# A change to a kernel

A Trainium2 kernel in raw Bass. Each change is traced through the code before it is run; then its result is given, and at the end why.

## The inputs

From the reference program:

~~~python
kernel_name = 'mk_xattn_ffn_d2_seqx_r2_54a787'
~~~

The reference program's inputs, by name, type and shape:

~~~text
x: float32 [2, 2048, 512]
ctx_1024: float32 [2, 128, 512]
itok_BxS_0_511: int32 [2, 2048]
L0_xattn_Wq: float32 [512, 512]
L0_xattn_Wkv: float32 [1024, 512]
L0_xattn_Wo: float32 [512, 512]
L0_ffn_rhs: float32 [512, 512]
L1_xattn_in_proj_weight: float32 [1536, 512]
L1_xattn_in_proj_bias: float32 [1536]
L1_xattn_out_w: float32 [512, 512]
L1_xattn_out_b: float32 [512]
L1_ffn_w_switch: float32 [512, 8]
L1_ffn_b_switch: float32 [8]
L1_ffn_w1: float32 [8, 512, 2048]
L1_ffn_b1: float32 [8, 2048]
L1_ffn_w2: float32 [8, 2048, 512]
L1_ffn_b2: float32 [8, 512]
~~~

## The kernel

This version passes the check below. Parts that the changes do not touch are left out, as marked.

~~~python
import numpy as np
import concourse.bass as bass
from concourse import mybir
from contextlib import ExitStack
P = 128
B, S, D = 2, 2048, 512
T = B * S
KEYS = 128
H, HD = 16, 32
KC = D // P
HPC = H // KC
SUP = 512
NSUB = SUP // P
NSUP = T // SUP
NSUP_B = NSUP // B
NT = T // P
E, F = 8, 2048
CAP = T // 2 // E
RT = CAP // P
# ... lines 20 to 22 left out
ROW = D + 4
# ... lines 24 to 30 left out
NS = 2 * NSUP
RING = 6
def build(nc, x, ctxT, segT, seg, wq0, wkv0, wo0, rhs, wqkv1, bq1, bk1, bv1, wo1, bo1,
          wsw, bsw, w1, b1, w2, b2, out):
    fp32, bf16, f32r = mybir.dt.float32, mybir.dt.bfloat16, mybir.dt.float32r
    i32, u32 = mybir.dt.int32, mybir.dt.uint32
    ALU, ACT, AX = mybir.AluOpType, mybir.ActivationFunctionType, mybir.AxisListType
    x2_dram = nc.dram_tensor("x2_scratch", [T, D], fp32, kind="Internal").ap()
    slots_dram = nc.dram_tensor("slots_scratch", [E * CAP, ROW], fp32, kind="Internal").ap()
# ... lines 40 to 43 left out
    slot_tiles = slots_dram.rearrange("(n p) d -> n p d", p=P)
    ctx = ExitStack()
    with ctx:
# ... lines 47 to 50 left out
        def sb(name, shape, dt):
            return attn.enter_context(nc.sbuf_tensor(name, shape, dt))
        def sem(name):
            return ctx.enter_context(nc.semaphore(name))
# ... lines 55 to 70 left out
        inv = sb("inv", [P, SUP], fp32)
# ... lines 72 to 102 left out
        t_moments, t_mean_var = sb("t_moments", [P, NSUB, 6], fp32), sb("t_mean_var", [P, NSUB, 2], fp32)
        t_var_eps, t_rstd = sb("t_var_eps", [P, NSUB], fp32), sb("t_rstd", [P, NSUB], fp32)
# ... lines 105 to 115 left out
        pick = sb("pick", [P, E], fp32)
        logits, expl = sb("logits", [P, NSUB, E], fp32), sb("expl", [P, NSUB, E], fp32)
        top8, top_at = sb("top8", [P, NSUB, 8], fp32), sb("top_at", [P, NSUB, 8], u32)
        route, psum_e, pmax, scale_t = (sb("route", [P, NSUB], fp32), sb("psum_e", [P, NSUB], fp32),
                                        sb("pmax", [P, NSUB], fp32), sb("scale_t", [P, NSUB], fp32))
        lane8 = sb("lane8", [P, E], fp32)
        onehot = sb("onehot", [P, NSUB, E], bf16)
# ... lines 123 to 129 stand in the diff
        bv_sb = rscale
        bo_sb = zrow[:, 0:D]
        wk_stage = (probs[:, :, :], xn[:, :, :])
# ... lines 133 to 138 left out
        LAST = NS - 1
        def raw_of(s, m):
            if s == LAST and m >= KC // 2:
                return c_raw_last[:, m - KC // 2, :]
            return c_raw[:, (KC * s + m) % RING, :]
        def c_of(s):
            return (c_full, cT_hi, cT_lo) if s < LAST else (c_full_last, qT_lo, qT_hi)
        def xn_of(s):
            return probs if s == LAST - 1 else xn
        def xs_of(s):
            return xs0 if s < NSUP or (s - NSUP) % 2 else xs1
# ... lines 150 to 152 left out
        def mb(name, shape, dt):
            return moe.enter_context(nc.sbuf_tensor(name, shape, dt))
        NR = NU
        w1_raw = mb("w1_raw", [P, NR, KC, UF], fp32)
        w2_raw = mb("w2_raw", [P, NR, UC, D], fp32)
        w2_hi, w2_lo = mb("w2_hi", [P, 2, UC, D], f32r), mb("w2_lo", [P, 2, UC, D], f32r)
        tT_hi, tT_lo = mb("tT_hi", [P, KC, CAP], f32r), mb("tT_lo", [P, KC, CAP], f32r)
        hid = mb("hid", [P, 2, UC, CAP], fp32)
# ... lines 161 to 173 stand in the diff
        hT_bank, y_bank, tt_bank = (banks[0:2], banks[6:8]), banks[2:4], banks[4:6]
        def out_bank(s, j):
            return st_bank[0] if (s, j) in ((LAST - 1, 2), (LAST, 1), (LAST, 3)) else o_bank
        def rt_bank(s, j):
            if s >= LAST - 1:
                return st_bank[1 + j % 2]
            return (o_bank, pv_bank if s < LAST - 2 else q_bank)[j % 2]
        def log_bank(s):
            return o_bank if s < LAST - 2 else pv_bank if s == LAST - 1 else q_bank
        def counts(s):
# ... lines 184 to 189 stand in the diff
            return (st_bank[j], (pv_bank, q_bank, st_bank[2], st_bank[3])[j])[m == KC - 1]
        ld_w = {n: sem("ld_" + n) for n in
                ("ctx", "wk0", "wv0", "wk1", "wv1", "wq0", "wo0", "wq1", "wo1", "rhs", "small", "bv", "bo")}
        consts_ready, pool_step, dve_step = sem("consts_ready"), sem("pool_step"), sem("dve_step")
        bias_scaled, dve_consts, met = sem("bias_scaled"), sem("dve_consts"), sem("met")
# ... lines 195 to 210 left out
        st_done, exp_done = sem("st_done"), sem("exp_done")
        pv_done, craw_done, sum_done = sem("pv_done"), sem("craw_done"), sem("sum_done")
        inv_done, inv_store, invb_load = sem("inv_done"), sem("inv_store"), sem("invb_load")
        c_mul, c_hi_done, c_lo_done = sem("c_mul"), sem("c_hi_done"), sem("c_lo_done")
        o_done, res_done, xb_biased = sem("o_done"), sem("res_done"), sem("xb_biased")
# ... lines 216 to 220 left out
        rt_done, rt_evac, r_log, r_log_evac, r_lt, r_lt_evac = (
            sem("rt_done"), sem("rt_evac"), sem("r_log"), sem("r_log_evac"), sem("r_lt"), sem("r_lt_evac"))
        r_step, r_negtop, r_exp, r_hot, r_cum, r_place, r_slot, r_plain = (
            sem("r_step"), sem("r_negtop"), sem("r_exp"), sem("r_hot"), sem("r_cum"), sem("r_place"),
            sem("r_slot"), sem("r_plain"))
        plain_store, plain_late, slot_store = sem("plain_store"), sem("plain_late"), sem("slot_store")
        w_load = [[sem(f"w{n}_load{r}") for r in range(NR)] for n in (1, 2)]
# ... lines 228 to 235 stand in the diff
        SMALL = [(seg_col[:, :], segT), (bq_sb[:, :], bq1), (bk_sb[:, :], bk1),
                 (wsw_sb[:, :, 0:E], wsw.rearrange("(k p) n -> p k n", p=P)), (bsw_sb[0:E, :], bsw), (b1_sb[:, :], b1)]
# ... lines 238 to 240 left out
        SLOTS_ALL = 16 * NT
        def layer(s):
            return s // NSUP
# ... lines 244 to 253 left out
        def wait(e, s, v):
            if not isinstance(v, int) or v > 0:
                e.wait_ge(s, v)
        def wait_apart(e, s, v):
            wait(e, s, v)
            e.sem_inc(met, 1)
# ... lines 260 to 267 left out
        def _(sp):
            def load(dst, src, s):
                sp.dma_start(dst, src).then_inc(s, 16)
            def chunked(w):
                return w.rearrange("(k p) n -> p k n", p=P)
            def load_x(s, j, dst, sems):
                if layer(s) == 1:
                    sp.wait_ge(x2_store[j], 16 * (s - NSUP + 1))
                load(dst[:, j, :], (x_tiles, x2_tiles)[layer(s)][NSUB * (s % NSUP) + j, :, :], sems[j])
# ... lines 277 to 285 left out
            sp.wait_ge(consts_ready, 4)
            for dst, src in SMALL:
                load(dst, src, ld_w["small"])
            for j in range(NSUB):
                sp.wait_ge(xT_done, j + 1)
                load_x(1, j, xa, xa_load)
            load(wk_stage[1], chunked(wqkv1[:, D:2 * D]), ld_w["wk1"])
            load(wv_stage[1], chunked(wqkv1[:, 2 * D:3 * D]), ld_w["wv1"])
            load(bv_sb[:, :], bv1.to_broadcast([P, D]), ld_w["bv"])
            w1_u = w1.rearrange("e (k p) (u f) -> e u p k f", p=P, u=NU)
            w2_u = w2.rearrange("e (u c p) d -> e u p c d", p=P, u=NU)
# ... lines 297 to 303 stand in the diff
                    load(tok[:, r, :], slot_tiles[RT * e + r, :, :], tok_load)
                load(b2_sb[:, :], b2[bass.ds(e, 1), :].to_broadcast([P, D]), b2_load)
            def w1_load(e, u):
                load(w1_raw[:, u, :, :], w1_u[e, u, :, :, :], w_load[0][u])
            def w2_load(e, u):
                load(w2_raw[:, u, :, :], w2_u[e, u, :, :, :], w_load[1][u])
            def unit_loads(e, u):
                wait(sp, w_lo_done[0], NU * (e - 1) + u + 1)
                w1_load(e, u)
                wait(sp, w_lo_done[1], NU * (e - 1) + u + 1)
# ... lines 314 to 320 left out
                result_loads(e)
            def inverse_rows(s):
# ... lines 323 to 332 stand in the diff
            def bias_rows(s, j):
                sp.wait_ge(res_done, NSUB * (s - 1) + j + 1)
                load_x(s, j, xb, xb_load)
            def plain_rows(s, j):
                n = NSUB * (s - NSUP) + j
                sp.wait_ge(r_plain, n + 1)
                load(out_tiles[n, :, :], xn_of(s)[:, j, :], plain_store if s < LAST - 1 else plain_late)
            for i in range(-2, NS - 1):
                F, X, O, TT = i + 1, i + 2, i - 1, i - 2
# ... lines 342 to 344 left out
                if X > 1 and real(X):
                    for j in range(NSUB):
                        sp.wait_ge(xT_done, NSUB * (X - 1) + j + 1)
                        load_x(X, j, xa, xa_load)
                if 0 < X < NSUP:
                    sp.wait_ge(seg_clamped, X)
                    load_seg(X)
                if i == -1:
                    sp.wait_ge(wq_done, 1)
                    load(w_stage, chunked(wo0), ld_w["wo0"])
                if i == 0:
                    sp.wait_ge(wo_done, 1)
                    load(w_stage, chunked(rhs), ld_w["rhs"])
                if i == 3:
                    sp.wait_ge(rhs_done, KC)
                    load(w_stage, chunked(wqkv1[:, 0:D]), ld_w["wq1"])
                if i == 7:
                    sp.wait_ge(wq_done, 2)
                    load(w_stage, chunked(wo1), ld_w["wo1"])
                    sp.wait_ge(slot_zero, 16 * E * RT)
# ... lines 365 to 367 left out
                if i == 1:
                    sp.wait_ge(v_done, 2 * B)
                    for j in range(NSUB):
                        load_x(0, j, xb, xb_load)
                if real(TT):
                    bias_rows(O, NSUB - 1)
                    for j in range(NSUB):
                        n = NSUB * TT + j
                        if layer(TT) == 0:
                            sp.wait_ge(x2_done, n + 1)
# ... lines 378 to 383 left out
                if 2 <= i < 6:
                    sp.wait_ge(zrow_done, 1)
                    for n in range(NSUB * (i - 2), NSUB * (i - 1)):
                        load(slot_tiles[n, :, :], zrow[:, :], slot_zero)
            inverse_rows(LAST - 1)
# ... lines 389 to 395 stand in the diff
                plain_rows(LAST - 2, j)
            sp.wait_ge(q_done, KC * NS)
            for u in range(NU):
                if u == NU // 2:
                    sp.wait_ge(c_mul, KC * NS)
# ... lines 401 to 403 left out
            sp.wait_ge(st_done, HPC * KC * NS)
            sp.wait_ge(pv_done, KC * NS)
            for u in range(NU):
                w2_load(0, u)
            for j in range(NSUB):
                plain_rows(LAST, j)
            sp.wait_ge(slot_store, SLOTS_ALL)
            sp.wait_ge(plain_store, PLAIN_ALL)
            sp.wait_ge(plain_late, LATE_ALL)
            rows_load(0)
            expert(0, True, units=False)
            with sp.Fori(1, E - 1) as e:
                expert(e, True)
            expert(E - 1, False)
        @block.gpsimd
        def _(pool):
            g_ = nc.gpsimd
            steps = [0]
            def step(ins):
                steps[0] += 1
                ins.then_inc(pool_step, 1)
                pool.wait_ge(pool_step, steps[0])
            def sets(s):
# ... lines 427 to 431 left out
                g_.tensor_scalar(seg_f[:, :], seg_f[:, :], set_add[:, 0:1], set_inv[:, 0:1],
                                 ALU.add, ALU.mult).then_inc(seg_step, 1)
                pool.wait_ge(seg_step, 3 * s + 1)
                g_.tensor_scalar(seg_n[:, :], seg_f[:, :], MAGIC, -MAGIC, ALU.add, ALU.add).then_inc(seg_step, 1)
                pool.wait_ge(seg_step, 3 * s + 2)
                g_.tensor_tensor(seg_f[:, :], seg_f[:, :], seg_n[:, :], ALU.subtract).then_inc(seg_step, 1)
                pool.wait_ge(seg_step, 3 * s + 3)
                wait(pool, st_done, HPC * KC * (s - 1))
                g_.tensor_scalar(q_sets[:, s % 2, :], seg_f[:, :], set_top[:, 0:1], 1.0,
                                 ALU.is_lt, ALU.mult).then_inc(sets_done, 1)
            def inverse_root(ve, mv, r, ready, count, mid, mid_count, done):
                wait_apart(pool, ready, count)
                g_.tensor_scalar(ve, mv, EPS, 0.0, ALU.add, ALU.add).then_inc(mid, 1)
                pool.wait_ge(mid, mid_count)
                n = ve.shape[1]
                g_.tensor_tensor(r, ve, eps_half[:, 0:n], ALU.pow).then_inc(done, 1)
# ... lines 448 to 451 left out
            g_.affine_select(out=ident[:, :], in_=ident[:, :], compare_op=ALU.not_equal, fill=1.0,
                             base=0, pattern=[[-1, P]], channel_multiplier=1).then_inc(consts_ready, 1)
# ... lines 454 to 456 left out
            g_.iota(set_num[:, :], pattern=[[0, 1]], base=0, channel_multiplier=1,
                    allow_small_or_imprecise_dtypes=True).then_inc(consts_ready, 1)
            g_.memset(wsw_sb[:, :, :], 0.0).then_inc(consts_ready, 1)
            g_.memset(bsw_sb[:, :], 0.0).then_inc(consts_ready, 1)
# ... lines 461 to 466 left out
            for g in range(HPC):
                step(g_.affine_select(out=picks, in_=picks,
                                      compare_op=ALU.not_equal, fill=1.0, base=-HD * g,
                                      pattern=[[-1, KC], [0, KEYS]], channel_multiplier=1))
                for r in (KC, KC + 1):
                    step(g_.affine_select(out=picks[:, :, KEYS - 1:KEYS], in_=picks[:, :, KEYS - 1:KEYS],
                                          compare_op=ALU.not_equal, fill=1.0, base=-(HD * g + r),
                                          pattern=[[0, KC], [0, 1]], channel_multiplier=1))
            step(g_.tensor_copy(kaux[:, :, :], picks))
            g_.memset(negm[:, :, :, :], 0.0).then_inc(consts_ready, 1)
# ... lines 477 to 484 left out
            g_.affine_select(out=upto[:, :], in_=upto[:, :], compare_op=ALU.is_ge, fill=0.0,
                             base=0, pattern=[[1, P]], channel_multiplier=-1).then_inc(consts_ready, 1)
            step(g_.memset(zrow[:, :], 0.0))
            g_.iota(zrow[:, D:D + 1].bitcast(i32), pattern=[[0, 1]], base=NOWHERE,
                    channel_multiplier=0).then_inc(zrow_done, 1)
            g_.memset(carry[:, :], 0.0)
            g_.memset(onesb[:, :], 1.0)
            g_.iota(lane8[:, :], pattern=[[1, E]], base=0, channel_multiplier=0,
                    allow_small_or_imprecise_dtypes=True)
# ... lines 494 to 499 stand in the diff
                                      base=-HD * k, pattern=[[-1, E]], channel_multiplier=1))
            pool.sem_inc(consts_ready, 1)
            def ln_columns(s):
                wait(pool, m_done, s)
                pool.wait_ge(dve_consts, 2)
                for c, part in enumerate((ln_hi[:, :].bitcast(fp32), ln_lo[:, :])):
                    g_.tensor_copy(negm[:, :, :, KC + c],
                                   part[:, NSUB * s:NSUB * (s + 1)].unsqueeze(2).to_broadcast([P, NSUB, HPC]))\
                        .then_inc(ln_col, 1)
            def add_residual(s, j):
                pool.wait_ge(f_deq, NSUB * s + j + 1)
                g_.tensor_tensor(xs0[:, j, 0:D], xs0[:, j, 0:D], xn[:, j, :], ALU.add).then_inc(x2_done, 1)
            def bias_xb(s, j):
                pool.wait_ge(xb_load[j], 16 * (s + 1))
                if s == NSUP and j == 0:
                    pool.wait_ge(ld_w["bo"], 16)
                g_.tensor_tensor(xb[:, j, :], xb[:, j, :], bo_sb, ALU.add).then_inc(xb_biased, 1)
            def scatter_rows(s):
                wait_apart(pool, r_slot, s - NSUP + 1)
                if s == NSUP:
# ... lines 520 to 526 stand in the diff
                mid = real(i)
                int8_tail = real(TT) and layer(TT) == 0
                if i == -2:
                    continue
                if real(TT):
                    tail_root(TT, 1)
                if real(O) and layer(O) == 1:
                    for j in range(NSUB):
                        bias_xb(O, j)
# ... lines 536 to 542 left out
                if F == NSUP:
                    pool.wait_ge(m_done, NSUP)
                    g_.memset(negm[:, :, :, KC:KC + 2], 0.0).then_inc(ln_col, 1)
# ... lines 546 to 551 left out
            tail_root(LAST - 2, 1)
            for j in range(NSUB):
                bias_xb(LAST - 1, j)
# ... lines 555 to 582 stand in the diff
        @block.scalar
        def _(act):
            a = nc.scalar
            def k_high(L, m):
                act.wait_ge(k_done, KC * L + m + 1)
                src = (st_bank[2], st_bank[3], pv_bank, o_bank)[m] if L == 0 else o_bank
# ... lines 589 to 593 left out
            def exps(s, m):
                for g in range(HPC):
                    act.wait_ge(st_done, HPC * (KC * s + m) + g + 1)
                    if g == 0:
                        wait(act, sum_done, KC * s + m)
                    a.activation(probs[:, g, :], st_bank[g][:, :], ACT.Exp).then_inc(exp_done, 1)
            def q_high(s, m):
                act.wait_ge(q_done, KC * s + m + 1)
                wait(act, st_done, HPC * (KC * (s - 1) + m + 1))
# ... lines 603 to 607 left out
            def c_copy(s, m):
                n = KC * s + m
                act.wait_ge(pv_done, n + 1)
                if s == LAST and m >= KC // 2:
                    act.wait_ge(q_done, KC * NS)
                else:
                    wait(act, c_mul, n + 1 - RING)
                if n < RING:
                    act.wait_ge(v_done, B)
                a.activation(raw_of(s, m), pv_bank[:, :], ACT.Copy).then_inc(craw_done, 1)
            def c_high(s, m):
                act.wait_ge(c_mul, KC * s + m + 1)
                if s < LAST:
                    wait(act, o_done, NSUB * s)
                else:
                    act.wait_ge(st_done, HPC * KC * NS)
                full, hi, lo = c_of(s)
                a.activation(hi[:, m, :], full[:, m, :], ACT.Copy).then_inc(c_hi_done, 1)
# ... lines 626 to 636 left out
            def aux_copy(s):
                act.wait_ge(m_done, s + 1)
                wait(act, st_done, HPC * KC * s)
                a.activation(aux[:, :], st_bank[3][:, :], ACT.Copy).then_inc(aux_done, 1)
            def tail_norm(s, j):
# ... lines 642 to 644 left out
                elif s == LAST - 1:
                    act.wait_ge(sum_done, KC * NS)
# ... lines 647 to 698 left out
            for i in range(-2, NS - 1):
                F, X, O, TT = i + 1, i + 2, i - 1, i - 2
# ... lines 701 to 832 left out
            def hidden(e, u):
                c = NU * e + u
                wait(act, e_hlo, c - 1)
                for f in range(UC):
                    if f % 2 == 0:
                        act.wait_ge(e_h, RT * c + f // 2 + 1)
                    a.activation(hid[:, u % 2, f, :], hT_bank[u % 2][f // 2][:, CAP * (f % 2):CAP * (f % 2 + 1)], ACT.Relu,
                                 bias=b1_sb[:, bass.ds(c * UC + f, 1)]).then_inc(e_relu, 1)
# ... lines 841 to 849 left out
            act.wait_ge(sum_done, KC * NS)
            act.wait_ge(o_done, NSUB * NS)
            w2_high(0, 0)
            act.wait_ge(plain_store, PLAIN_ALL)
            act.wait_ge(plain_late, LATE_ALL)
            act.wait_ge(slot_store, 16 * NT)
            w1_high(0, 0)
            rows_high(0)
            w1_high(0, 1)
            hidden(0, 0)
            w2_high(0, 1)
            def expert(e, more):
                for u in range(NU):
                    one, two = ahead(e, u, 1, more), ahead(e, u, 2, more)
                    if more and u == NU - 2:
                        rows_high(e + 1)
                    if two:
# ... lines 867 to 876 left out
        def _(dve):
            v = nc.vector
            steps = [0]
            def step(ins):
                steps[0] += 1
                ins.then_inc(dve_step, 1)
                dve.wait_ge(dve_step, steps[0])
            def aggregate(n_rows, mom, mv, s1, s2, n):
                for j in range(n_rows):
                    wait_apart(dve, s1, n_rows * n + j + 1)
                    v.bn_aggr(mv[:, j, :], mom[:, j, :]).then_inc(s2, 1)
            def x_stat(s):
                for j in range(NSUB):
                    dve.wait_ge(xa_load[j], 16 * (s + 1))
                    v.bn_stats(moments[:, j, :], xa[:, j, :]).then_inc(x_stats, 1)
                aggregate(NSUB, moments, mean_var, x_stats, x_aggr, s)
            def x_shifts(s):
                dve.wait_ge(x_rstd, s + 1)
                v.scalar_tensor_tensor(shift[:, :], mean_var[:, :, 0], -1.0, rstd[:, :],
                                       ALU.mult, ALU.mult).then_inc(x_shift, 1)
            def k_low(L, m):
# ... lines 898 to 901 left out
                if L == 0:
                    v.tensor_tensor(kT_lo[:, L, :, m, :], src, hi, ALU.subtract).then_inc(k_lo_done, 1)
                else:
                    v.scalar_tensor_tensor(kT_lo[:, L, :, m, :], src, bk_sb[:, m:m + 1], hi,
                                           ALU.add, ALU.subtract).then_inc(k_lo_done, 1)
            def v_copy(L, b):
# ... lines 908 to 910 left out
                else:
                    dve.wait_ge(ld_w["bv"], 16)
                    v.tensor_tensor(v_sb[:, L, b, :], o_bank[:, :], bv_sb[:, :], ALU.add).then_inc(v_evac, 1)
            def wq_low(L):
                dve.wait_ge(wq_hi_done, L + 1)
                v.scalar_tensor_tensor(wq_lo[:, :, :], w_stage, SCALE, wq_hi[:, :, :].bitcast(fp32),
                                       ALU.mult, ALU.subtract).then_inc(wq_done, 1)
            def wo_low(L):
                dve.wait_ge(wo_hi_done, L + 1)
                v.tensor_tensor(wo_lo[:, :, :], w_stage, wo_hi[:, :, :].bitcast(fp32),
                                ALU.subtract).then_inc(wo_done, 1)
# ... lines 922 to 941 left out
            def rhs_scale():
# ... lines 943 to 945 left out
                dve.sem_inc(rhs_evac, 1)
            def rhs_inverse():
                step(v.reciprocal(xn[:, 1, :], rscale[:, :]))
            def rhs_quantise(k):
# ... lines 950 to 952 left out
                v.tensor_scalar(rq[:, k, :], xn[:, 0, :], MAGIC, MAGIC, ALU.add, ALU.subtract).then_inc(rhs_done, 1)
            def row_max(s, m):
                for g in range(HPC):
                    dve.wait_ge(r_done, HPC * (KC * s + m) + g + 1)
                    if m == 0 and g == 0:
                        dve.wait_ge(consts_ready, 5)
# ... lines 959 to 975 left out
            def key_sets():
# ... lines 977 to 987 left out
                v.tensor_scalar(k_sets[:, :], key_row[:, :], set_top[:, 1:2], HIDE,
                                ALU.is_gt, ALU.mult).then_inc(sets_ready, 1)
            def x_low(s, j):
                dve.wait_ge(xT_hi_done, NSUB * s + j + 1)
                v.tensor_tensor(xT_lo[:, :, cols128(j)],
                                x_bank(s, j)[:, :].rearrange("p (k t) -> p k t", k=KC),
                                xT_hi[:, :, cols128(j)].bitcast(fp32), ALU.subtract).then_inc(xT_lo_done, 1)
            def q_low(s, m):
                dve.wait_ge(q_hi_done, KC * s + m + 1)
                if layer(s) == 0:
                    v.tensor_tensor(qT_lo[:, m, :], q_bank[:, :], qT_hi[:, m, :].bitcast(fp32),
                                    ALU.subtract).then_inc(q_lo_done, 1)
                else:
                    v.scalar_tensor_tensor(qT_lo[:, m, :], q_bank[:, :], bq_sb[:, m:m + 1],
                                           qT_hi[:, m, :].bitcast(fp32), ALU.add, ALU.subtract)\
                        .then_inc(q_lo_done, 1)
            def inverse(s, h):
                half = slice(SUP // 2 * h, SUP // 2 * (h + 1))
                if h == 0:
                    dve.wait_ge(sum_done, KC * (s + 1))
                    wait(dve, inv_store, 16 * s)
# ... lines 1009 to 1018 stand in the diff
                dve.wait_ge(c_hi_done, KC * s + m + 1)
                full, hi, lo = c_of(s)
                v.tensor_tensor(lo[:, m, :], full[:, m, :], hi[:, m, :].bitcast(fp32),
                                ALU.subtract).then_inc(c_lo_done, 1)
            def residual(s, j):
                dve.wait_ge(o_done, NSUB * s + j + 1)
                if layer(s) == 0:
                    dve.wait_ge(xb_load[j], 16 * (s + 1))
                    wait(dve, x2_store[j], 16 * s)
                    if s == 0:
                        dve.wait_ge(v_done, 2 * B)
                else:
                    dve.wait_ge(xb_biased, NSUB * (s - NSUP) + j + 1)
                    wait(dve, slot_store, 16 * NSUB * (s - NSUP - 1))
                    if s in (NSUP, NSUP + 1):
                        dve.wait_ge(x2_store[j], 16 * NSUP)
                    if s == LAST:
                        dve.wait_ge(r_plain, NSUB * (LAST - 1 - NSUP))
                v.tensor_tensor(xs_of(s)[:, j, 0:D], out_bank(s, j)[:, :], xb[:, j, :], ALU.add).then_inc(res_done, 1)
            def tail_stat(s, h):
                for j in (2 * h, 2 * h + 1):
                    dve.wait_ge(res_done, NSUB * s + j + 1)
                    v.bn_stats(t_moments[:, j, :], xs_of(s)[:, j, 0:D]).then_inc(t_stats, 1)
                for j in (2 * h, 2 * h + 1):
                    wait_apart(dve, t_stats, NSUB * s + j + 1)
                    v.bn_aggr(t_mean_var[:, j, :], t_moments[:, j, :]).then_inc(t_aggr, 1)
# ... lines 1045 to 1050 stand in the diff
                two = slice(2 * h, 2 * h + 2)
                for j in (2 * h, 2 * h + 1):
                    dve.wait_ge(tn_done, NSUB * s + j + 1)
# ... lines 1054 to 1056 left out
                v.tensor_scalar(lscale[:, two], amax[:, two], 1e-12, float(np.float32(1) / np.float32(127)),
                                ALU.max, ALU.mult).then_inc(f_scale, 1)
                dve.wait_ge(f_scale, 2 * s + h + 1)
                v.reciprocal(linv[:, two], lscale[:, two]).then_inc(f_linv, 1)
            def dequantise(s, j):
                dve.wait_ge(f_acc, NSUB * s + j + 1)
                v.scalar_tensor_tensor(xn[:, j, :], f_bank[j][:, :], lscale[:, j:j + 1], rscale[:, :],
                                       ALU.mult, ALU.mult).then_inc(f_deq, 1)
# ... lines 1065 to 1072 left out
            def choose(s):
# ... lines 1074 to 1081 left out
                v.tensor_tensor(expl[:, :, :], logits[:, :, :],
                                top8[:, :, 0:1].to_broadcast([P, NSUB, E]), ALU.subtract).then_inc(r_negtop, 1)
# ... lines 1084 to 1087 left out
                v.tensor_tensor(onehot[:, :, :], lane8[:, :].unsqueeze(1).to_broadcast([P, NSUB, E]),
                                route[:, :].unsqueeze(2).to_broadcast([P, NSUB, E]), ALU.is_equal)\
                    .then_inc(r_hot, 1)
            def place_counts(s):
                n = s - NSUP
                dve.wait_ge(r_cum, n + 1)
                link(v.tensor_tensor(place[:, :, :], counts(s)[:, 0:NSUB * E].rearrange("p (j e) -> p j e", e=E),
# ... lines 1095 to 1107 stand in the diff
                link(v.scalar_tensor_tensor(slot_f[:, :], route[:, :], float(CAP), pos[:, :], ALU.mult, ALU.add))
# ... lines 1109 to 1116 stand in the diff
                                       ALU.mult, ALU.add).then_inc(r_plain, 1)
            dve.wait_ge(consts_ready, 2)
            set_shapes()
# ... lines 1120 to 1129 left out
            v.tensor_scalar(bq_sb[:, :], bq_sb[:, :], SCALE, 0.0, ALU.mult, ALU.add).then_inc(bias_scaled, 1)
            last_key()
            for i in range(-2, NS - 1):
                F, X, O, TT = i + 1, i + 2, i - 1, i - 2
                mid, fr, xx, oo, tt = real(i), real(F), X > 0 and real(X), real(O), real(TT)
                int8_tail, route_tail = tt and layer(TT) == 0, tt and layer(TT) == 1
                if i > -2:
# ... lines 1137 to 1196 left out
                    if fr:
                        q_low(F, 2)
                        row_max(F, 1)
# ... lines 1200 to 1205 stand in the diff
                    if oo:
                        residual(O, 0)
                    if route_tail:
# ... lines 1209 to 1246 left out
            for m in range(KC):
                c_scale(LAST - 1, m)
            for m in range(KC):
                c_low(LAST - 1, m)
            residual(LAST - 1, 0)
            choose(LAST - 2)
            residual(LAST - 1, 1)
# ... lines 1254 to 1270 stand in the diff
            residual(LAST, 1)
            tail_stat(LAST, 0)
            choose(LAST - 1)
            residual(LAST, 2)
            tail_shift(LAST, 0)
# ... lines 1276 to 1288 stand in the diff
                dve.wait_ge(w_hi_done[0], NU * e + u + 1)
                v.tensor_tensor(w1_lo[:, u % 2, :, :], w1_raw[:, u, :, :], w1_hi[:, u % 2, :, :].bitcast(fp32),
                                ALU.subtract).then_inc(w_lo_done[0], 1)
            def w2_low(e, u):
                dve.wait_ge(w_hi_done[1], NU * e + u + 1)
                v.tensor_tensor(w2_lo[:, u % 2, :, :], w2_raw[:, u, :, :], w2_hi[:, u % 2, :, :].bitcast(fp32),
                                ALU.subtract).then_inc(w_lo_done[1], 1)
            def rows_low(e):
                for r in range(RT):
                    dve.wait_ge(e_T_hi, RT * e + r + 1)
                    v.tensor_tensor(tT_lo[:, :, cols128(r)], tt_bank[r][:, :].rearrange("p (k t) -> p k t", k=KC),
                                    tT_hi[:, :, cols128(r)].bitcast(fp32), ALU.subtract).then_inc(e_T_lo, 1)
# ... lines 1301 to 1312 stand in the diff
                wait(dve, e_y, c - 1)
                v.tensor_tensor(h_lo[:, u % 2, :, :], hid[:, u % 2, :, :], h_hi[:, u % 2, :, :].bitcast(fp32),
                                ALU.subtract).then_inc(e_hlo, 1)
            def results(e):
# ... lines 1317 to 1320 left out
                for r in range(RT):
                    v.tensor_tensor(y_sb[:, r, :], y_bank[r][:, :], b2_sb[:, :], ALU.add).then_inc(e_yb, 1)
                v.tensor_copy(tok_id[:, :], tok[:, :, D].bitcast(i32)).then_inc(e_id, 1)
                for r in range(RT):
                    dve.wait_ge(e_yb, RT * e + r + 1)
                    v.scalar_tensor_tensor(y_sb[:, r, :], y_sb[:, r, :], tok[:, r, D + 1:D + 2], tok[:, r, 0:D],
                                           ALU.mult, ALU.add).then_inc(e_yout, 1)
            w2_low(0, 0)
            dve.wait_ge(plain_store, PLAIN_ALL)
            dve.wait_ge(plain_late, LATE_ALL)
            dve.wait_ge(slot_store, SLOTS_ALL)
            rows_norm(0)
            w1_low(0, 0)
            rows_low(0)
            w1_low(0, 1)
            hidden_low(0, 0)
            w2_low(0, 1)
            def expert(e, more):
                for u in range(NU):
                    one, two = ahead(e, u, 1, more), ahead(e, u, 2, more)
# ... lines 1341 to 1357 left out
        def _(pe):
# ... lines 1359 to 1391 left out
            def project_q(s, m):
                if m == 0:
                    pe.wait_ge(wq_done, layer(s) + 1)
# ... lines 1395 to 1472 left out
            def weighted(s, m):
                L, b, n = layer(s), batch(s), HPC * (KC * s + m + 1)
                pe.wait_ge(exp_done, n)
                wait(pe, craw_done, KC * s + m)
                if m == 0:
# ... lines 1478 to 1481 left out
                    wait(pe, inv_done, 2 * s)
# ... lines 1483 to 1495 left out
            def project_out(s, j):
                if j == 0:
                    pe.wait_ge(wo_done, layer(s) + 1)
# ... lines 1499 to 1516 left out
                mm.then_inc(o_done, 1)
            def int8_transpose(s, h):
                pe.wait_ge(f_z, NSUB * s + 2 * h + 2)
                if h == 0:
                    pe.wait_ge(craw_done, KC * (s + 2))
# ... lines 1522 to 1528 left out
            def int8_product(s, j):
# ... lines 1530 to 1532 left out
                if j < 2:
                    pe.wait_ge(exp_done, HPC * KC * (s + 2) + j + 1)
                elif j == 2:
                    pe.wait_ge(q_lo_done, KC * (s + 3) + 2)
                for k in range(KC):
                    mm = t.matmul(f_bank[j][:, :], zT[:, j % 2, k, :], rq[:, k, :], start=(k == 0), stop=(k == KC - 1))
                mm.then_inc(f_acc, 1)
# ... lines 1540 to 1545 stand in the diff
                    pe.wait_ge(res_done, NSUB * (s + 1))
                elif j == 1 and s < LAST - 2:
                    pe.wait_ge(craw_done, KC * (s + 2))
                elif j == 1:
                    pe.wait_ge(q_lo_done, KC * NS)
                elif j == 2:
                    pe.wait_ge(rt_evac, NSUB * n + 1)
                else:
                    pe.wait_ge(rt_evac, NSUB * n + 2)
                    if s < LAST - 2:
                        pe.wait_ge(craw_done, KC * (s + 2) + 1)
# ... lines 1557 to 1559 left out
                mm.then_inc(rt_done, 1)
            def route_logits(s):
                n = s - NSUP
# ... lines 1563 to 1569 stand in the diff
                        mm = t.matmul(log_bank(s)[head(k), cols128(j)], wsw_sb[:, k, :], xrT[j][:, k, :],
                                      start=True, stop=True, tile_position=(0, HD * k))
                mm.then_inc(r_log, 1)
# ... lines 1573 to 1579 left out
            def route_counts(s):
                pe.wait_ge(r_hot, s - NSUP + 1)
                for j in range(NSUB + 1):
                    for k in range(min(j, NSUB - 1) + 1):
                        full_tile = k < j
# ... lines 1585 to 1590 stand in the diff
                for c in range(KC):
                    mm = t.transpose(o_bank[:, cols128(c)], xn[:, 0, cols128(c)], ident[:, :])
# ... lines 1593 to 1600 left out
            pe.wait_ge(consts_ready, 1)
# ... lines 1602 to 1605 left out
            for i in range(-2, NS - 1):
                F, X, O, TT = i + 1, i + 2, i - 1, i - 2
# ... lines 1608 to 1710 left out
            logits_back(LAST - 2)
            project_out(LAST - 1, 1)
# ... lines 1713 to 1718 stand in the diff
            project_out(LAST, 0)
            route_transpose(LAST - 1, 2)
# ... lines 1721 to 1732 left out
            def rows_transpose(e):
                for r in range(RT):
                    pe.wait_ge(e_xn, RT * e + r + 1)
# ... lines 1736 to 1809 left out
~~~

## The check

Each version is built for the chip and then run in the instruction-level simulator with its race detector on. The run must end, and the outputs must be finite and agree with the reference within bounds. A version can fail by a data race, a semaphore race, a deadlock, NaN or inf, wrong values, a read of memory that it has not written, or a refusal by the build. The simulator fills memory that was never written with NaN and refuses most reads of bytes that still belong to an earlier tile. The race detector takes semaphore waits and drains, with what follows from them, as order. Queue order serves between TensorE's matmuls and transposes, except in the row-tile case below; on another engine it does not order a compute instruction's write after an earlier compute instruction's read, whatever the distance. It also counts as data races, when nothing orders them, two engines on one PSUM bank and 32-partition quadrant, reads included; two matmuls from different row tiles of one tiling mode into one bank and quadrant; and two Pool instructions in which different Q7 cores both read or both write the same 16 partitions, the cores being counted from each operand's start partition. A wait on an engine's compute instruction covers its earlier compute instructions. Most reads of SBUF or PSUM bytes last written under another tensor's name are refused, padding included.

## Change 1, to the kernel above

~~~diff
--- before.py
+++ after.py
@@ -123,7 +123,8 @@
         upto, onesb = sb("upto", [P, P], bf16), sb("onesb", [P, P], bf16)
         carry, place = sb("carry", [P, E], fp32), sb("place", [P, NSUB, E], fp32)
         pos, full = sb("pos", [P, NSUB], fp32), sb("full", [P, NSUB], fp32)
-        slot_f, slot = sb("slot_f", [P, NSUB], fp32), sb("slot", [P, NSUB], u32)
+        slot_f, slot = sb("slot_f", [P, NSUB], fp32), sb("slot", [P, 2, NSUB], u32)
+        spread = sb("spread", [P, KC, P], fp32)
         token_num = sb("token_num", [P, NT], i32)
         logP = q_sets[:, :, :].rearrange("p a b -> p (a b)").bitcast(fp32)
         w_stage = xs1[:, :, :].rearrange("p a b -> p (a b)")[:, 0:KC * D].rearrange("p (k n) -> p k n", k=KC)
@@ -161,13 +162,9 @@
         h_hi, h_lo = mb("h_hi", [P, 2, UC, CAP], f32r), mb("h_lo", [P, 2, UC, CAP], f32r)
         w1_hi, w1_lo = mb("w1_hi", [P, 2, KC, UF], f32r), mb("w1_lo", [P, 2, KC, UF], f32r)
         tok = mb("tok", [P, RT, ROW], fp32)
-        tokn = mb("tokn", [P, RT, D], fp32)
+        tokn = mb("tokn", [P, RT, ROW], fp32)
         b2_sb = mb("b2_sb", [P, D], fp32)
         y_sb = mb("y_sb", [P, RT, D], fp32)
-        e_moments = mb("e_moments", [P, RT, 6], fp32)
-        e_mean_var = mb("e_mean_var", [P, RT, 2], fp32)
-        e_var_eps = mb("e_var_eps", [P, RT], fp32)
-        e_rstd = mb("e_rstd", [P, RT], fp32)
         tok_id = mb("tok_id", [P, RT], u32)
         banks = [ctx.enter_context(nc.psum_tensor(f"bank{i}", [P, 512], fp32)) for i in range(8)]
         st_bank, pv_bank, sum_bank, o_bank, q_bank = banks[0:4], banks[4], banks[5], banks[6], banks[7]
@@ -184,6 +181,7 @@
             return log_bank(s)[:, 2 * NSUB * E:(3 * NSUB + 1) * E]
         def x_bank(s, j):
             return (st_bank[0], st_bank[1], q_bank, sum_bank)[j] if s == 0 else st_bank[X_BANK[j]]
+        spread_bank = (st_bank[3], st_bank[1], st_bank[2], pv_bank)
         z_bank = (pv_bank, o_bank)
         f_bank = (st_bank[0], st_bank[1], q_bank, o_bank)
         def r_bank(m, j):
@@ -228,8 +226,7 @@
         w_hi_done = [sem(f"w{n}_hi_done") for n in (1, 2)]
         w_lo_done = [sem(f"w{n}_lo_done") for n in (1, 2)]
         tokn_load, tok_load, b2_load = sem("tokn_load"), sem("tok_load"), sem("b2_load")
-        e_stats, e_aggr, e_rstd_step, e_rstd_done, e_xn = (sem("e_stats"), sem("e_aggr"), sem("e_rstd_step"),
-                                                      sem("e_rstd"), sem("e_xn"))
+        e_xn, scattered, spread_done = sem("e_xn"), sem("scattered"), sem("spread_done")
         e_T, e_T_hi, e_T_lo = sem("e_T"), sem("e_T_hi"), sem("e_T_lo")
         e_h, e_relu, e_hhi, e_hlo = sem("e_h"), sem("e_relu"), sem("e_hhi"), sem("e_hlo")
         e_y, e_yb, e_yout, e_id, y_store = sem("e_y"), sem("e_yb"), sem("e_yout"), sem("e_id"), sem("y_store")
@@ -297,7 +294,7 @@
             def rows_load(e):
                 wait(sp, e_T, RT * e)
                 for r in range(RT):
-                    load(tokn[:, r, :], slot_tiles[RT * e + r, :, 0:D], tokn_load)
+                    load(tokn[:, r, :], slot_tiles[RT * e + r, :, :], tokn_load)
             def result_loads(e):
                 wait(sp, e_yout, RT * e)
                 for r in range(RT):
@@ -323,10 +320,7 @@
                 sp.wait_ge(inv_done, 2 * (s + 1))
                 load(inv_dram[s % 2, :, :].rearrange("g (m n) -> (g m) n", m=KC), inv[0:P:8, :], inv_store)
                 sp.wait_ge(inv_store, 16 * (s + 1))
-                if s < LAST:
-                    wait(sp, o_done, NSUB * s)
-                else:
-                    sp.wait_ge(st_done, HPC * KC * NS)
+                wait(sp, o_done, NSUB * s)
                 for g in range(HPC):
                     load(c_of(s)[0][head(g), :, :].rearrange("p m n -> p (m n)"),
                          inv_dram[s % 2, g:g + 1, :].to_broadcast([HD, KC * SUP]), invb_load)
@@ -389,7 +383,6 @@
             bias_rows(LAST - 1, NSUB - 1)
             bias_rows(LAST, 0)
             bias_rows(LAST, 1)
-            inverse_rows(LAST)
             bias_rows(LAST, 2)
             bias_rows(LAST, 3)
             for j in range(NSUB):
@@ -494,6 +487,11 @@
             g_.iota(token_num[:, :], pattern=[[P, NT]], base=0, channel_multiplier=1)
             g_.memset(xs0[:, :, D:ROW], 0.0)
             g_.memset(xs1[:, NSUB - 1, ROW - NSUB * (ROW - D):ROW], 0.0)
+            step(g_.memset(spread[:, :, :], 0.0))
+            step(g_.affine_select(out=spread[:, :, :].rearrange("q m (g n) -> q m g n", g=HPC),
+                                  in_=spread[:, :, :].rearrange("q m (g n) -> q m g n", g=HPC),
+                                  compare_op=ALU.not_equal, fill=1.0, base=0,
+                                  pattern=[[-(HD // KC), KC], [-HD, HPC], [0, HD]], channel_multiplier=1))
             step(g_.memset(pick[:, :], 0.0))
             for k in range(KC):
                 step(g_.affine_select(out=pick[:, :], in_=pick[:, :], compare_op=ALU.not_equal, fill=1.0,
@@ -520,7 +518,7 @@
                     pool.wait_ge(slot_zero, 16 * E * RT)
                 for j in range(NSUB):
                     pool.indirect_dma_start(
-                        slots_dram, bass.IndirectOffsetOnAxis(ap=slot[:, j:j + 1], axis=0),
+                        slots_dram, bass.IndirectOffsetOnAxis(ap=slot[:, s % 2, j:j + 1], axis=0),
                         xs_of(s)[:, j, :], None, bounds_check=E * CAP - 1, oob_is_err=False).then_inc(slot_store, 16)
             for i in range(-2, NS - 1):
                 F, X, O, TT = i + 1, i + 2, i - 1, i - 2
@@ -555,28 +553,24 @@
             tail_root(LAST - 1, 0)
             bias_xb(LAST, 0)
             bias_xb(LAST, 1)
+            bias_xb(LAST, 2)
             tail_root(LAST - 1, 1)
+            bias_xb(LAST, 3)
             scatter_rows(LAST - 2)
-            bias_xb(LAST, 2)
-            bias_xb(LAST, 3)
             tail_root(LAST, 0)
             tail_root(LAST, 1)
             scatter_rows(LAST - 1)
             scatter_rows(LAST)
-            def roots(e):
-                inverse_root(e_var_eps[:, :], e_mean_var[:, :, 1], e_rstd[:, :], e_aggr, RT * (e + 1),
-                             e_rstd_step, e + 1, e_rstd_done)
+            pool.sem_inc(scattered, 1)
             def scatter(e):
                 for r in range(RT):
                     wait_apart(pool, e_yout, RT * e + r + 1)
                     pool.indirect_dma_start(
                         out, bass.IndirectOffsetOnAxis(ap=tok_id[:, r:r + 1], axis=0),
                         y_sb[:, r, :], None, bounds_check=T - 1, oob_is_err=False).then_inc(y_store, 16)
-            roots(0)
             pool.wait_ge(plain_store, PLAIN_ALL)
             pool.wait_ge(plain_late, LATE_ALL)
             with pool.Fori(0, E - 1) as e:
-                roots(e + 1)
                 scatter(e)
             scatter(E - 1)
             pool.wait_ge(y_store, 16 * E * RT)
@@ -1009,10 +1003,15 @@
                 v.reciprocal(inv[:, half], sum_bank[:, half]).then_inc(inv_done, 1)
             def c_scale(s, m):
                 n = KC * s + m
+                full = c_of(s)[0]
+                if m == 0:
+                    dve.wait_ge(craw_done, KC * (s + 1))
+                if s == LAST:
+                    dve.wait_ge(spread_done, m + 1)
+                    v.tensor_tensor(full[:, m, :], spread_bank[m][:, :], raw_of(s, m), ALU.mult).then_inc(c_mul, 1)
+                    return
                 if m == 0:
                     dve.wait_ge(invb_load, 16 * HPC * (s + 1))
-                    dve.wait_ge(craw_done, KC * (s + 1))
-                full = c_of(s)[0]
                 v.tensor_tensor(full[:, m, :], raw_of(s, m), full[:, m, :],
                                 ALU.mult).then_inc(c_mul, 1)
             def c_low(s, m):
@@ -1045,6 +1044,10 @@
             def tail_shift(s, h):
                 two = slice(2 * h, 2 * h + 2)
                 dve.wait_ge(t_rstd_done, 2 * s + h + 1)
+                if layer(s) == 1:
+                    v.tensor_copy(xs_of(s)[:, two, D + 2], t_rstd[:, two])
+                    v.scalar_tensor_tensor(xs_of(s)[:, two, D + 3], t_mean_var[:, two, 0], -1.0, t_rstd[:, two],
+                                           ALU.mult, ALU.mult)
                 v.scalar_tensor_tensor(t_shift[:, two], t_mean_var[:, two, 0], -1.0, t_rstd[:, two],
                                        ALU.mult, ALU.mult).then_inc(t_shift_done, 1)
             def token_scale(s, h):
@@ -1095,13 +1098,14 @@
                                      carry[:, :].unsqueeze(1).to_broadcast([P, NSUB, E]), ALU.add))
                 link(v.tensor_tensor(carry[:, :], counts(s)[:, NSUB * E:(NSUB + 1) * E], carry[:, :], ALU.add))
                 dve.sem_inc(r_place, 1)
-            def place_tokens(s):
-                n = s - NSUP
-                dve.wait_ge(r_exp, n + 1)
+            def place_scale(s):
+                dve.wait_ge(r_exp, s - NSUP + 1)
                 link(v.tensor_reduce(psum_e[:, :], expl[:, :, :], AX.X, ALU.add))
                 link(v.reciprocal(pmax[:, :], psum_e[:, :]))
                 link(v.reciprocal(psum_e[:, :], pmax[:, :]))
                 link(v.tensor_tensor(scale_t[:, :], pmax[:, :], psum_e[:, :], ALU.mult))
+            def place_tokens(s):
+                n = s - NSUP
                 link(v.tensor_tensor(place[:, :, :], place[:, :, :], onehot[:, :, :], ALU.mult))
                 link(v.tensor_reduce(pos[:, :], place[:, :, :], AX.X, ALU.add))
                 mark(v.tensor_scalar(full[:, :], pos[:, :], CAP + 0.5, float(NOWHERE), ALU.is_gt, ALU.mult))
@@ -1109,8 +1113,8 @@
                 link(v.tensor_tensor(slot_f[:, :], slot_f[:, :], full[:, :], ALU.add))
                 mark(v.tensor_copy(xs_of(s)[:, :, D + 1], scale_t[:, :]))
                 mark(v.tensor_copy(xs_of(s)[:, :, D].bitcast(i32), token_num[:, NSUB * n:NSUB * (n + 1)]))
-                wait(dve, slot_store, 16 * NSUB * n)
-                v.tensor_scalar(slot[:, :], slot_f[:, :], -1.0, 0.0, ALU.add, ALU.add).then_inc(r_slot, 1)
+                wait(dve, slot_store, 16 * NSUB * (n - 1))
+                v.tensor_scalar(slot[:, s % 2, :], slot_f[:, :], -1.0, 0.0, ALU.add, ALU.add).then_inc(r_slot, 1)
                 assert count[0] == ROUTE_STEPS * (n + 1)
             def plain(s, j):
                 v.scalar_tensor_tensor(xn_of(s)[:, j, :], xn_of(s)[:, j, :], scale_t[:, j:j + 1], xs_of(s)[:, j, 0:D],
@@ -1200,6 +1204,7 @@
                     if xx and not route_tail:
                         x_shifts(X)
                     if route_tail:
+                        place_scale(TT)
                         place_tokens(TT)
                     if i == 1:
                         rhs_inverse()
@@ -1254,17 +1259,18 @@
             tail_stat(LAST - 1, 0)
             inverse(LAST, 0)
             inverse(LAST, 1)
+            tail_shift(LAST - 1, 0)
             residual(LAST - 1, 2)
-            tail_shift(LAST - 1, 0)
+            for m in range(KC):
+                c_scale(LAST, m)
             place_counts(LAST - 2)
-            place_tokens(LAST - 2)
+            for m in range(KC):
+                c_low(LAST, m)
             residual(LAST - 1, 3)
             tail_stat(LAST - 1, 1)
+            place_scale(LAST - 2)
+            place_tokens(LAST - 2)
             tail_shift(LAST - 1, 1)
-            for m in range(KC):
-                c_scale(LAST, m)
-            for m in range(KC):
-                c_low(LAST, m)
             for j in range(NSUB):
                 plain(LAST - 2, j)
             residual(LAST, 0)
@@ -1276,13 +1282,16 @@
             residual(LAST, 3)
             tail_stat(LAST, 1)
             tail_shift(LAST, 1)
+            place_scale(LAST - 1)
             place_counts(LAST - 1)
             place_tokens(LAST - 1)
             for j in range(NSUB):
                 plain(LAST - 1, j)
             choose(LAST)
+            place_scale(LAST)
             place_counts(LAST)
             place_tokens(LAST)
+            dve.wait_ge(scattered, 1)
             for j in range(NSUB):
                 plain(LAST, j)
             def w1_low(e, u):
@@ -1301,12 +1310,8 @@
             def rows_norm(e):
                 dve.wait_ge(tokn_load, 16 * RT * (e + 1))
                 for r in range(RT):
-                    v.bn_stats(e_moments[:, r, :], tokn[:, r, :]).then_inc(e_stats, 1)
-                aggregate(RT, e_moments, e_mean_var, e_stats, e_aggr, e)
-                dve.wait_ge(e_rstd_done, e + 1)
-                for r in range(RT):
-                    v.tensor_scalar(tokn[:, r, :], tokn[:, r, :], e_mean_var[:, r, 0:1], e_rstd[:, r:r + 1],
-                                    ALU.subtract, ALU.mult).then_inc(e_xn, 1)
+                    v.tensor_scalar(tokn[:, r, 0:D], tokn[:, r, 0:D], tokn[:, r, D + 2:D + 3], tokn[:, r, D + 3:D + 4],
+                                    ALU.mult, ALU.add).then_inc(e_xn, 1)
             def hidden_low(e, u):
                 c = NU * e + u
                 dve.wait_ge(e_hhi, c + 1)
@@ -1540,6 +1545,8 @@
             def route_transpose(s, j):
                 n = s - NSUP
                 pe.wait_ge(tn_done, NSUB * s + j + 1)
+                if s == LAST - 1 and j == 0:
+                    pe.wait_ge(c_mul, KC * LAST + 3)
                 if s >= LAST - 1:
                     pe.wait_ge(rt_evac, NSUB * n + j - 1)
                 elif j == 0:
@@ -1563,7 +1570,7 @@
                 pe.wait_ge(consts_ready, 7)
                 pe.wait_ge(rt_evac, NSUB * (n + 1))
                 if s >= LAST - 1:
-                    pe.wait_ge(craw_done, KC * NS)
+                    pe.wait_ge(c_mul, KC * NS)
                     pe.wait_ge(r_place, n - 1)
                 for j in range(NSUB):
                     for k in range(KC):
@@ -1585,6 +1592,14 @@
                         mm = t.matmul(counts(s)[:, E * j:E * (j + 1)], (onesb if full_tile else upto)[:, :],
                                       onehot[:, k, :], start=(k == 0), stop=(k == min(j, NSUB - 1)))
                 mm.then_inc(r_cum, 1)
+            def spread_inverse():
+                pe.wait_ge(consts_ready, 7)
+                pe.wait_ge(exp_done, HPC * KC * NS)
+                pe.wait_ge(craw_done, KC * NS)
+                pe.wait_ge(inv_done, 2 * NS)
+                for m in range(KC):
+                    t.matmul(spread_bank[m][:, :], spread[:, m, :], inv[:, :],
+                             start=True, stop=True).then_inc(spread_done, 1)
             def rhs_transpose():
                 pe.wait_ge(rhs_amax, 1)
                 pe.wait_ge(v_evac, 2 * B)
@@ -1713,6 +1728,7 @@
             weighted(LAST, 3)
             project_out(LAST - 1, 2)
             route_counts(LAST - 2)
+            spread_inverse()
             project_out(LAST - 1, 3)
             route_transpose(LAST - 1, 0)
             route_transpose(LAST - 1, 1)
~~~

### Trace

1. The diff in order.
- `slot` becomes [P,2,NSUB]; `spread` [P,KC,P] fp32 is new.
- `tokn` widens to ROW; the expert LN buffers and semaphores go. `spread_bank` names st_bank[3], st_bank[1], st_bank[2] and pv_bank.
- `scattered` and `spread_done` are new. SP loads whole rows and drops `inverse_rows(LAST)`.
- Pool builds `spread`, indexes `slot[:, s % 2, j:j+1]`, moves bias_xb(LAST,2..3), bumps `scattered` and drops `roots`.
- DVE `c_scale(LAST)` reads `spread_bank`. `tail_shift` writes xs columns D+2 and D+3. `place_scale` is split off. The slot_store wait uses n-1, the epilogue is reordered, and `rows_norm` becomes one instruction for each `r`.
- PE gains `spread_inverse` and c_mul waits.

2. Do the spread weights pick the same rows as the old DMA? `inv[0:P:8]` read as "(g m)" puts head g, chunk m at partition 8(4g+m) = 32g+8m. The affine pattern fills 1.0 where q - 8m - 32g = 0. For m=3, g=3, q is 120 and output partitions 96..127 get it. The mapping is identical. Both Pool instructions go through `step`, ahead of the later `pool.sem_inc(consts_ready, 1)`; PE waits for 7, as `route_logits` does for `pick`.

3. Can a zero weight meet an infinity in `inv`? `v.reciprocal(inv[:, half], sum_bank[:, half])` already covers all 128 partitions in the passing kernel, and `ones_sum` gives each row of `sum_bank` a positive sum of `Exp` outputs, so all rows are finite. Operands are fp32 by fp32, M=128, N=512, one bank each, start=True. The DVE multiply has one PSUM and one SBUF input, which is legal: the Trainium skill's PSUM page forbids only two PSUM tensor inputs.

4. Are the four banks free? `spread_inverse` waits exp_done 4·4·16=256, so all st banks have been read by Exp; craw_done 64, so pv has been read; inv_done 32, both halves of the last tile. project_out(LAST-1,2) writes st_bank[0], which is not in the list. counts(LAST-2) sits in q_bank. The next writer of st_bank[1] is route_transpose(LAST-1,0), with c_mul ≥ 4·15+3=63, so chunks 0..2 have been read: st3, st1, st2. The j=1 transpose into st2 follows the same wait on PE. Logits of LAST-1 use pv and wait c_mul 64. Every reuse is covered.

5. Who protected c_full_last before? The removed SP wait was st_done HPC·KC·NS=256. Now `c_scale(LAST,0)` waits spread_done 1, PE issued that after exp_done 256, and each Exp waited its st_done. `inv_done` also covers earlier DVE work. The inv_store wait in inverse(LAST,0) is 16·15=240, met by inverse_rows(LAST-1). The second half of the w1 loads waits c_mul 64, after PE has read inv; the w2 loads come later on the same SP stream.

6. Slot ping-pong: n=0 and n=1 skip the wait; n=2 waits 64, n=6 waits 320, n=7 waits 384. Buffer s%2 was last used by n-2, whose completion count is 64(n-1). Correct value.

7. Can another scatter's increments meet such a wait? In the loop place_tokens(TT) precedes residual(O,0), which waits 64·(TT-NSUP), scatters through TT-1. Formerly place_tokens had waited that count before r_slot. Now, at TT=9, residual(10,0) waits 64; if Pool issued scatter(9) before that wait passed, its increments could fill the count while scatter(8) is incomplete. The Trainium skill's DMA page warns exactly of sharing a semaphore between DMAs in flight. What decides is where Pool calls scatter_rows(TT), and that is left out. In the printed epilogue scatter_rows(LAST-2) comes after tail_root(LAST-1,0), which needs t_aggr of LAST-1, hence residual(LAST-1,0). If the loop has that form, scatter(TT) issues only after residual(O,0) has passed, and the count is exact. The printed epilogue is safe; the loop remains open.

8. Epilogue counts: residual(LAST,0) waits 384 before place_tokens(LAST-1), when only n=0..5 are issued, so exact. place_tokens(LAST) repeats 384, already observed by DVE.

9. Rows: `tail_shift` writes rstd to D+2 and -mean·rstd to D+3 for each layer-1 tile. The xs buffer is free by the residual wait on scatter s-2. Later r_slot covers these writes. tokn·(D+2)+(D+3) is the same normalisation over the same xs columns. Empty slots hold zrow: x 0, D+2 and D+3 zero, output 0, as LN of a zero row gave. tokn reload still waits e_T. Bytes are written before read.

10. `place_scale` overwrites scale_t after plain of the previous tile read it. r_exp for this tile follows r_negtop, a DVE increment issued after those reads in the epilogue, so the write is ordered. The steps per tile are unchanged in sum, and the assert sits after both parts.

11. Deadlock in the reorder? c_low(LAST,m) now precedes tail_shift(LAST-1,1) on DVE and waits c_hi_done. If ACT ran tail_norm(LAST-1,2) before c_high(LAST), a cycle would form; the ACT epilogue is left out. PE prints project_out(LAST,0), which needs c_low, before route_transpose(LAST-1,2), consistent with c_high first. route_transpose(LAST-1,0) needs c_mul 63, posted before any c_low, so an ACT evacuation of transpose 0 ahead of c_high would not lock either.

12. Pool and SP: bias_xb(LAST,2) needs residual(LAST-1,2), which precedes the second tail_stat on DVE. bias_xb(LAST,3) follows tail_root(LAST-1,1), after residual(LAST-1,3). `scattered` is raised after scatter_rows(LAST), whose r_slot DVE gives before waiting for it. No cycle.

13. Space: spread adds 2048 B in the attention part, slot 16 B; the total cannot be formed from the printed lines.

14. The forecast leans to a pass. The riskiest access is the spread matmul into st and pv banks, closed by exp_done 256, craw_done 64 and the c_mul waits. The remaining doubts are the loop's scatter position against the slot_store count, then the unchanged ACT order against the moved c_low.

Verdict before the run: it passes the check (chance of passing: 68 in 100).

### Result

The version failed with a semaphore race.

~~~text
SemaphoreRace: Pool (I-1329) increments semaphore 216:slot_store from 64 to 80 and is not ordered after DVE (I-5901)'s wait for it >= 64, which can be met by Pool (I-1292) (incremented it to 16), Pool (I-1295) (incremented it to 32), Pool (I-1298) (incremented it to 48), Pool (I-1301) (incremented it to 64) and also by Pool (I-1295) (incremented it to 32), Pool (I-1298) (incremented it to 48), Pool (I-1301) (incremented it to 64) and this update: on hardware the wait may pass after either.
~~~

## Trying a fix

Step 7 names this race: DVE I-5901, likely residual(10, 0), waits for 64; Pool I-1292 to I-1301 are scatter_rows(8), and I-1329 opens scatter_rows(9). `scatter_rows` must supply the dropped order itself, counting 64n before issuing, which keeps the relaxed `slot` wait.

~~~diff
--- before.py
+++ after.py
@@ -515,4 +515,5 @@
             def scatter_rows(s):
                 wait_apart(pool, r_slot, s - NSUP + 1)
+                wait(pool, slot_store, 16 * NSUB * (s - NSUP))
                 if s == NSUP:
                     pool.wait_ge(slot_zero, 16 * E * RT)
~~~

Each scatter's increments now follow all 64n increments counted before it, so every DVE wait for a multiple of 64 is exact, in the loop and the epilogue. Pool waits only for its own issued DMAs, so no cycle arises, and no space is added. What remains is a fault hidden behind this one, such as the left-out ACT order against the moved `c_low`, or another race in the reordered epilogue. Chance of passing: 77 in 100.

The patched version passed the check.

The pass confirms that one Pool wait closes the race and brings no cycle. That DVE's wait sits in `residual(10, 0)` rests on left-out lines and stays likely. The patch, not run on a chip, cures the fault and keeps the two `slot` halves. It gives up overlap between scatters: each waits until the one before has landed, as before the change. The old wait for 64n in `place_tokens`, ahead of `r_slot`, would give the same order, but DVE would then do the waiting.

## Why change 1 failed

Deciding rule: an increment that a wait for at least a count did not count, and that could fill that count in place of a counted one, must be ordered after that wait, or after the increments that the wait counted.

Before the change `place_tokens(9)` waited for 16·4·1=64 ahead of `r_slot`, so scatter 9 could not start early. With `16 * NSUB * (n - 1)` the value is 0 and `wait` emits nothing. The patch restores the second kind of order on Pool.

A chip can be harmed: the Trainium skill's DMA page says increments from two in-flight DMAs on one semaphore mix. `residual(10, 0)` could overwrite `xs1` while scatter 8 still reads it. No chip run shows it.

The trace in hindsight. Step 7 went wrong in its weighing. It named the exact hazard ("its increments could fill the count while scatter(8) is incomplete"), then softened it with "If the loop has that form, scatter(TT) issues only after residual(O,0) has passed". That leans on the epilogue's Pool order for a loop whose scatter call is left out.

The epilogue also differs on DVE: there `place_tokens(LAST-2)` now follows `residual(LAST-1, 3)`, while in the loop `place_tokens(TT)` precedes `residual(O, 0)`. The only printed guard had gone, so a semaphore race deserved the forecast.

Step 6's "Correct value" checked only the total, not which DMAs could supply it. Step 8's epilogue counts hold on recount. The second doubt, step 11's ACT order, concerns code that the patch leaves alone, and the patched version passes.

To carry over. When a buffer is doubled and a wait on a shared DMA semaphore is loosened by one round, check every other wait on that semaphore: the removed wait may have kept the next round's increments from filling it.
